# Two non-local attention layers with pooled keys and residuals, four images

A Trainium2 kernel in Tile, and a series of changes to it. Each change is traced through the code, then its result is given.

The kernel runs eight blocks, one per image and layer, and each block has nine pairs of two 512-query halves against 2304 pooled keys in 18 tiles. TensorE writes scores into two-bank tiles of tag "sc" (2 slots), ScalarE takes a shifted exponential, and TensorE accumulates the values, except the last pair's, into the single "av" tile, with rows 0-63 and 64-127 of the array working on different key halves. VectorE adds up the exponentials, and DMAs on the `nc.sync` and `nc.gpsimd` queues broadcast the reciprocals and, for most pairs, fold the sums and add the residual. Dependencies between accesses to a tile are tracked automatically, and a slot is reused once the earlier tile's last access is done. The last two pairs finish after the step loop, where a flag built from the sums chooses between the short ending and `general_blocks`, which recomputes everything.

## The inputs

The reference program's inputs, by name, type and shape:

~~~text
x: float32 [4, 128, 96, 96]
L0_conv_g_w: float32 [64, 128]
L0_conv_g_b: float32 [64]
L0_conv_theta_w: float32 [64, 128]
L0_conv_theta_b: float32 [64]
L0_conv_phi_w: float32 [64, 128]
L0_conv_phi_b: float32 [64]
L0_conv_W_w: float32 [128, 64]
L0_conv_W_b: float32 [128]
L0_conv_bn_gamma: float32 [128]
L0_conv_bn_beta: float32 [128]
L0_conv_bn_mean: float32 [128]
L0_conv_bn_var: float32 [128]
L1_conv_g_w: float32 [64, 128]
L1_conv_g_b: float32 [64]
L1_conv_theta_w: float32 [64, 128]
L1_conv_theta_b: float32 [64]
L1_conv_phi_w: float32 [64, 128]
L1_conv_phi_b: float32 [64]
L1_conv_W_w: float32 [128, 64]
L1_conv_W_b: float32 [128]
L1_conv_bn_gamma: float32 [128]
L1_conv_bn_beta: float32 [128]
L1_conv_bn_mean: float32 [128]
L1_conv_bn_var: float32 [128]
~~~

## The kernel

This version passes the check below. Parts that the changes do not touch are left out, as marked.

~~~python
from contextlib import ExitStack
import concourse.bass as bass
import concourse.tile as tile
from concourse import mybir
from concourse.bass import ts
from concourse.masks import make_identity
from concourse._compat import with_exitstack
F32 = mybir.dt.float32
I32 = mybir.dt.int32
AF = mybir.ActivationFunctionType
ALU = mybir.AluOpType
AX = mybir.AxisListType
PSUM = bass.MemoryType.PSUM
P = 128
B, C, CI, H, W = 4, 128, 64, 96, 96
HW = H * W
NK = (H // 2) * (W // 2)
QT = 512
NQ = HW // QT
KT = 128
NKT = NK // KT
GT = 6
CC = 4 * W
BN_EPS = 1e-5
PARAMS = ["g_w", "g_b", "theta_w", "theta_b", "phi_w", "phi_b", "W_w", "W_b",
          "bn_gamma", "bn_beta", "bn_mean", "bn_var"]
PT = 2 * QT
NP = HW // PT
KB = 2
NB = NKT // KB
FIRST = 7
NU = 4
UB = 3
UN = 4 * W
UK = UN // 4
TB = NKT // 2
STEPS = (8, 9, 11, 12, 14, 17, 20, 23)
THETAS = 6
CENTRED = (3, 6)
ALONE = (1, 10)
LOADS = (4, 12)
STORE = 3
DRAIN = 15
FOLDS = (8, 9, 11, 12, 15), (17, 18, 20, 21, 24)
LAST_FOLDS = (8, 9, 11, 12, 17)
HALVES = (11, 1)
KEPT = 13
TURN = 9
AHEAD = 14
NORM, PROJECT = (1, 11), (3, 13)
PREPARE = (1, 4, 10)
SQ = 32
EXPS = 5
WARM = (6, 3)
CYCLE = 2 * NB
ORDER = ((0, 0), (1, 0), (0, 1), (2, 0), (1, 1), (3, 0), (2, 1), (3, 1))
SHIFT = 35.0
SUM_MIN, SUM_MAX = 1e-20, 1e30
@with_exitstack
def shifted_blocks(ctx: ExitStack, tc: tile.TileContext, x: bass.AP, layers, out: bass.AP):
    nc = tc.nc
    const = ctx.enter_context(tc.tile_pool(name="const", bufs=1))
    prep = ctx.enter_context(tc.tile_pool(name="prep", bufs=1))
    xp = ctx.enter_context(tc.tile_pool(name="xp", bufs=3))
    kvp = ctx.enter_context(tc.tile_pool(name="kvp", bufs=2))
    work = ctx.enter_context(tc.tile_pool(name="work", bufs=2))
    rowp = ctx.enter_context(
        tc.tile_pool(name="rowp", bufs=2, space=bass.MemoryType.DRAM)
    )
    heldp = ctx.enter_context(
        tc.tile_pool(name="heldp", bufs=1, space=bass.MemoryType.DRAM)
    )
    ps_sc = ctx.enter_context(tc.tile_pool(name="ps_sc", bufs=2, space=PSUM))
    ps_av = ctx.enter_context(tc.tile_pool(name="ps_av", bufs=1, space=PSUM))
    ps_misc = ctx.enter_context(tc.tile_pool(name="ps_misc", bufs=2, space=PSUM))
# ... lines 76 to 78 left out
    kept = const.tile([P, UN], F32, name="kept")
    ident, first_rows, late_rows = (kept[:, ts(i, P)] for i in range(3))
    make_identity(nc, ident)
    eps = const.tile([P, 1], F32, name="eps")
    nc.vector.memset(eps, BN_EPS)
    flag = const.tile([1, 1], I32, name="flag")
    nshift = const.tile([P, 1], F32, name="nshift")
    nc.vector.memset(nshift, -SHIFT)
    ones = const.tile([P, CI], F32, name="ones")
    nc.vector.memset(ones, 1.0)
    notes = const.tile([P, len(ORDER) * NP, 2], F32, name="notes")
    nc.vector.memset(notes, 0.0)
    stage = const.tile([P, NK], F32, name="stage")
    pooled = const.tile([P, 2, UB * UK], F32, name="pooled")
    sums = [const.tile([P, 2, UN], F32, name=f"sums_{i}") for i in range(2)]
    parts = const.tile([P, SQ], F32, name="parts")
    nc.vector.memset(parts, 1.0)
    limits = const.tile([P, 2], F32, name="limits")
    for i, limit in enumerate((SUM_MAX, 1.0 / SUM_MIN)):
        nc.vector.memset(limits[:, i : i + 1], limit)
    def new_x(b):
        return xp.tile([C, HW], F32, tag="x", name=f"x_{b}")
    def load_part(b, xt, i, n):
        src = x[b].rearrange("c h w -> c (h w)")
        nc.sync.dma_start(out=xt[:, ts(i, HW // n)], in_=src[:, ts(i, HW // n)])
    def load_x(b, n=6):
        xt = new_x(b)
        for i in range(n):
            load_part(b, xt, i, n)
        return xt
    def as_row(src):
        return src.rearrange("(o c) -> o c", o=1)
    def transposed(src, rows, cols, name, ps=None):
        if ps is None:
            ps = ps_misc.tile([P, QT], F32, tag="misc", name=f"{name}_ps")
        nc.tensor.transpose(ps[:cols, :rows], src, ident[:rows, :rows])
        t = const.tile([cols, rows], F32, name=name)
        nc.vector.tensor_copy(t, ps[:cols, :rows])
        return t
    def turned(dst, src):
        squares = [(i, j) for i in range(src.shape[0] // SQ) for j in range(src.shape[1] // SQ)]
        def step(some):
            for i, j in some:
                nc.vector.transpose(dst[ts(j, SQ), ts(i, SQ)], src[ts(i, SQ), ts(j, SQ)])
        return [lambda n=n: step(squares[n : n + 4]) for n in range(0, len(squares), 4)]
    class Layer:
        def __init__(self, l, p):
            self.l, self.p, self.col = l, p, {}
        def load_gphi(self, engines):
            self.gphi_nat = prep.tile([2 * CI, C], F32, tag="gphi_nat", name=f"gphi_nat_{self.l}")
            for i, key in enumerate(("g", "phi")):
                engines[i].dma_start(out=self.gphi_nat[ts(i, CI), :], in_=self.p[f"{key}_w"])
        def load_theta(self, engine):
            self.theta_nat = prep.tile([CI, C], F32, tag="theta_nat", name=f"theta_nat_{self.l}")
            engine.dma_start(out=self.theta_nat, in_=self.p["theta_w"])
        def load_W(self, engine):
            self.W_nat = prep.tile([C, CI], F32, tag="W_nat", name=f"W_nat_{self.l}")
            engine.dma_start(out=self.W_nat, in_=self.p["W_w"])
            self.g_b = prep.tile([C, CI], F32, tag="g_b", name=f"g_b_{self.l}")
            engine.dma_start(out=self.g_b, in_=self.p["g_b"].partition_broadcast(C))
        def make_std(self):
            self.std = prep.tile([C, 1], F32, name=f"std_{self.l}")
            nc.scalar.activation(self.std, self.col["bn_var"], AF.Sqrt, bias=eps)
        def make_gphi(self):
            self.gphi = transposed(self.gphi_nat, 2 * CI, C, f"gphiT_{self.l}")
        def make_theta(self, ps=None):
            self.theta = transposed(self.theta_nat, CI, C, f"thetaT_{self.l}", ps=ps)
        def make_scale(self):
            nc.vector.reciprocal(self.inv, self.std)
            nc.vector.tensor_mul(self.inv, self.inv, self.col["bn_gamma"])
            nc.vector.tensor_scalar(self.W_bn, self.W_nat, self.inv, None, ALU.mult)
        def steps_gphi(self):
            self.gphi = const.tile([C, 2 * CI], F32, name=f"gphiT_{self.l}")
            return turned(self.gphi, self.gphi_nat)
        def steps_mixed(self):
            low, high = slice(0, CI), slice(CI, P)
            g, phi = slice(0, CI), slice(CI, 2 * CI)
            m = self.mixed = const.tile([P, 7, CI], F32, name=f"mixed_{self.l}")
            w, theta = self.gphi, self.theta
            sub, add = nc.vector.tensor_sub, nc.vector.tensor_add
            def crossed():
                nc.scalar.copy(m[low, 3, :], theta[high])
                nc.scalar.copy(m[high, 1:3, :], w[low].rearrange("p (i c) -> p i c", i=2))
                nc.scalar.copy(m[high, 5, :], theta[low])
# ... lines 163 to 175 left out
            def crossed_again():
                nc.scalar.copy(m[high, 6, :], m[low, 6, :])
                nc.scalar.copy(m[low, 0, :], m[high, 0, :])
            def last():
                add(m[high, 6, :], m[high, 6, :], w[high, phi])
            return [crossed, lower, upper, crossed_again, last]
        def steps_theta(self):
            self.theta = const.tile([C, CI], F32, name=f"thetaT_{self.l}")
            return turned(self.theta, self.theta_nat)
        def steps_W(self):
            self.W = const.tile([2 * CI, C], F32, name=f"WT_{self.l}")
            self.W_bn = prep.tile([C, CI], F32, tag="W_bn", name=f"W_bn_{self.l}")
            self.inv = prep.tile([C, 1], F32, name=f"inv_{self.l}")
            twice = lambda: nc.scalar.copy(self.W[CI:, :], self.W[:CI, :])
            return [self.make_scale] + turned(self.W[:CI, :], self.W_bn) + [twice, self.make_shift]
        def make_shift(self):
            nc.vector.tensor_mul(self.g_b, self.g_b, self.W_bn)
            through = prep.tile([C, 1], F32, name=f"through_{self.l}")
            nc.vector.tensor_reduce(through, self.g_b, AX.X, ALU.add)
            shift = const.tile([C, 1], F32, name=f"shift_{self.l}")
# ... lines 196 to 201 left out
    def columns(wanted, name, engine, rows=None):
        rows_given = rows
        if rows is None:
            rows = prep.tile([SQ, C], F32, name=f"rows_{name}")
# ... lines 206 to 216 left out
        def make(between=None):
            cols = const.tile([C, SQ if between is None else len(wanted)], F32, name=f"cols_{name}")
# ... lines 219 to 225 left out
    def two_banks(name):
        return [ps_misc.tile([P, QT], F32, tag="misc", name=f"{name}_{i}") for i in range(2)]
    def crosswise(part, take):
        def half(step):
            for c in range(2):
                for i in range(2):
                    out, lhsT, rhs = part(i, ts(i ^ step, CI), c)
                    nc.tensor.matmul(out, lhsT=lhsT, rhs=rhs, start=step == 0, stop=step == 1)
        return (lambda: half(0)), (lambda: half(1)), take
    class Block:
        def __init__(self, xt, w, store, name):
            self.xt, self.w, self.store, self.name = xt, w, store, name
            self.whole, self.gphi = False, stage
        def begin_keys(self):
            name = self.name
            self.phi = kvp.tile([P, NK], F32, tag="phi", name=f"phi_{name}")
            self.gT = kvp.tile([P, NKT, CI], F32, tag="gT", name=f"gT_{name}")
            self.centre = kvp.tile([P, 1], F32, tag="centre", name=f"centre_{name}")
            if not self.whole:
                self.thetas = rowp.tile([P, HW // 2], F32, tag="thetas", name=f"thetas_{name}")
        def keys_of(self, k, c, h):
            if self.whole:
                return self.phi[ts(h, CI), ts(2 * k + c, CI)]
            plane = h if k < TB else 1 - h
            return self.planes()[ts(h, CI), plane, ts(2 * (k % TB) + c, CI)]
        def planes(self):
            return self.phi.rearrange("p (i n) -> p i n", i=2)
        def chunk(self, k, rows):
            first, height, left, width = ((0, 8, 0, 64), (8, 8, 0, 64), (0, 16, 64, 32))[k % 3]
            first += k // 3 * 16
            pixels = self.xt[rows, :].rearrange("p (h w) -> p h w", w=W)
            return pixels[:, first : first + height, left : left + width]
        def pool(self, k, ps):
            w = self.chunk(k, slice(0, CI)).shape[2] // 2
            nc.vector.tensor_reduce(
                self.gphi[:, ts(k, KT)].rearrange("p (h w) -> p h w", w=w),
                ps.rearrange("p (h a w b) -> p h w a b", a=2, b=2, w=w),
                AX.XY,
                ALU.max,
            )
        def products(self, k, ps, upper=True, lower=True):
            pixels = self.chunk(k, slice(0, P))
            n = pixels.shape[1] // 2
            some = slice(0 if upper else n, 2 * n if lower else n)
            cols = slice(0 if upper else QT // 2, QT if lower else QT // 2)
            for c in range(2):
                nc.tensor.matmul(
                    ps[ts(c, CI), cols], lhsT=self.w.gphi[:, ts(c, CI)],
                    rhs=pixels[:, some, :], start=True, stop=True,
                )
        def banks(self, j):
            if j % 2 == 0:
                return two_banks(f"gphi_ps_{self.name}_{j}")
            ps = ps_sc.tile([P, PT], F32, tag="sc", name=f"gphi_ps_{self.name}_{j}")
            return [ps[:, ts(i, QT)] for i in range(2)]
        def pooled(self, j):
            pss = self.banks(j)
            for step in (self.products, self.pool):
                for i in range(2):
                    step(j * KB + i, pss[i])
        def pooled_first(self):
            pss = self.banks(0) + self.banks(1)
            self.products(0, pss[0])
            self.products(2, pss[2], lower=False)
            self.pool(0, pss[0])
            self.products(1, pss[1])
            self.pool(1, pss[1])
            self.products(2, pss[2], upper=False)
            self.products(3, pss[3])
            return pss[2:]
        def chunks(self, j):
            pss = two_banks(f"gphi_ps_{self.name}_{j}")
            def part(i, rows, c):
                return (
                    pss[i][ts(c, CI), :], self.w.gphi[rows, ts(c, CI)],
                    self.chunk(j * KB + i, rows),
                )
            def take():
                for i in range(2):
                    self.pool(j * KB + i, pss[i])
            return crosswise(part, take)
        def centring(self, n):
            centre, gphi = self.centre, self.gphi
            nc.vector.tensor_reduce(centre[CI:, :], gphi[CI:, : n * KT], AX.X, ALU.add)
            nc.vector.tensor_scalar(
                centre[CI:, :], centre[CI:, :], -1.0 / (n * KT), None, ALU.mult
            )
        def centred(self, keys):
            nc.scalar.activation(
                self.phi[CI:, keys], self.gphi[CI:, keys], AF.Identity, bias=self.centre[CI:, :]
            )
        def copied(self, keys):
            nc.scalar.copy(self.phi[:CI, keys], self.phi[CI:, keys])
        def batch(self, j):
            self.centred(ts(j, KB * KT))
            self.copied(ts(j, KB * KT))
        def square(self, i, k):
            tiles = ts(i, GT)
            g = self.gphi[:CI, :].rearrange("p (t k) -> p t k", k=KT)
            for c in range(CI // 32):
                nc.vector.transpose(
                    self.gT[ts(k, 32), tiles, ts(c, 32)], g[ts(c, 32), tiles, ts(k, 32)]
                )
    class Unit:
# ... lines 330 to 339 left out
        def columns(self, j):
            return ts(UB * self.u + j, UN)
        def pixels(self, j, rows, u=None):
            halves = self.blk.xt[rows, :].rearrange("p (c n) -> p c n", c=2)
            return halves[:, :, ts(UB * (self.u if u is None else u) + j, UN)]
# ... lines 345 to 347 left out
            def load(dst, src):
                return lambda: nc.sync.dma_start(out=dst(), in_=src())
            def add(dst, src):
                return lambda: nc.gpsimd.dma_start(out=dst(), in_=src(), accum_op=ALU.add)
            def x(j, rows):
                return lambda: self.pixels(j, rows)
            def of(tile, rows):
                return lambda: tile[rows]
# ... lines 356 to 381 left out
        def mixed(self, rows, i):
            return self.blk.w.mixed[rows, i, :]
        def shared(self):
            low, high = slice(0, CI), slice(CI, P)
            self.both(
                (self.mixed(low, 0), sums[1][low]), (self.mixed(high, 0), self.pixels(0, high))
            )
        def shared_sum(self):
            nc.scalar.copy(self.s[:, 5, :], self.B)
            nc.scalar.copy(kept, self.A)
        def second(self):
            low, high = slice(0, CI), slice(CI, P)
            self.both(
# ... lines 395 to 397 left out
        def second_sum(self):
            nc.vector.tensor_add(self.s[:, 3, :], self.s[:, 4, :], self.B)
# ... lines 400 to 405 left out
        def third_sum(self):
            first = self.s[:, 5, :] if self.opens else kept
            nc.vector.tensor_add(self.s[:, 5, :], first, self.A)
            nc.vector.tensor_sub(self.s[:, 2, :], self.s[:, 1, :], self.B)
            nc.vector.tensor_add(self.s[:, 3, :], self.s[:, 3, :], self.s[:, 2, :])
# ... lines 411 to 417 left out
        def fourth_sum(self):
            nc.vector.tensor_add(self.s[:, 1, :], self.s[:, 1, :], self.A)
            nc.vector.tensor_add(self.s[:, 5, :], self.s[:, 0, :], self.B)
        def fifth(self):
            low, high = slice(0, CI), slice(CI, P)
            self.both(
                (self.mixed(low, 2), sums[0][low]), (self.blk.w.gphi[high, CI:], sums[0][high])
            )
        def fifth_sum(self):
            nc.vector.tensor_sub(self.s[:, 1, :], self.s[:, 1, :], self.A)
            nc.vector.tensor_sub(self.s[:, 2, :], self.B, self.s[:, 2, :])
            nc.vector.tensor_sub(self.s[:, 0, :], self.s[:, 0, :], self.B)
            nc.vector.tensor_sub(self.s[:, 3, :], self.s[:, 2, :], self.s[:, 4, :])
        def sixth(self):
            low, high = slice(0, CI), slice(CI, P)
            self.both(
                (self.mixed(low, 3), sums[0][low]), (self.mixed(high, 3), self.pixels(1, high))
            )
# ... lines 436 to 447 left out
        def seventh(self):
            low, high = slice(0, CI), slice(CI, P)
            self.both((self.mixed(low, 5), sums[0][low]), (self.mixed(high, 5), sums[1][high]))
# ... lines 451 to 457 left out
        def eighth(self):
            low, high = slice(0, CI), slice(CI, P)
            self.both((self.mixed(low, 6), sums[0][low]), (self.mixed(high, 6), sums[0][high]))
        def eighth_sum(self):
            nc.vector.tensor_sub(self.s[:, 4, :], self.s[:, 4, :], self.A)
            nc.vector.tensor_sub(self.s[:, 0, :], self.s[:, 0, :], self.A)
            nc.vector.tensor_add(self.s[:, 0, :], self.s[:, 0, :], self.B)
            self.put_theta(1, 4)
        def put_theta(self, j, i):
            nc.sync.dma_start(out=self.blk.thetas[:, self.columns(j)], in_=self.s[:, i, :])
        def pool(self, side, j, i):
            nc.vector.tensor_reduce(
                pooled[:, side, ts(j, UK)].rearrange("p (h w) -> p h w", w=W // 2),
                self.s[:, i, :].rearrange("p (h a w b) -> p h w a b", a=2, b=2, w=W // 2),
                AX.XY,
                ALU.max,
            )
# ... lines 475 to 481 left out
        def centring(self):
            centre = self.blk.centre
            nc.vector.tensor_reduce(centre[:CI, :], pooled[:CI, 1, :], AX.X, ALU.add)
            nc.vector.tensor_scalar(
                centre[:CI, :], centre[:CI, :], -1.0 / (UB * UK), None, ALU.mult
            )
        def spread(self):
# ... lines 489 to 494 left out
            for h in range(2):
                nc.scalar.copy(dst[ts(1 - h, CI), 1], dst[ts(h, CI), 0])
        def square(self, side):
            src = pooled[ts(side, CI), 0, :].rearrange("p (b k) -> p b k", k=32)
            for c in range(CI // 32):
                nc.vector.transpose(
                    self.blk.gT[ts(self.u, 32), ts(side, TB), ts(c, 32)], src[ts(c, 32)]
                )
    class Pair:
        def __init__(self, blk, p, number):
            self.blk, self.p, self.number = blk, p, number
            self.name = f"{blk.name}_{p}"
            self.es, self.avs = {}, None
        def runs(self, full):
            if self.blk.whole:
                return full[:, ts(self.p, PT)].rearrange("p (r n) -> p r n", r=2)
            return full.rearrange("p (r n) -> p r n", r=2)[:, :, ts(self.p, QT)]
        def theta(self, ps):
            for h in range(2):
                nc.tensor.matmul(
                    ps[ts(h, CI), :], lhsT=self.blk.w.theta,
                    rhs=self.runs(self.blk.xt)[:, h, :], start=True, stop=True,
                )
        def load_theta(self):
            self.th = work.tile([P, QT], F32, tag="theta", name=f"theta_{self.name}", bufs=3)
            nc.sync.dma_start(out=self.th, in_=self.blk.thetas[:, ts(self.p, QT)])
        def theta_alone(self):
# ... lines 522 to 530 left out
            def take():
                self.take_theta(pss[0])
                nc.vector.tensor_add(self.th, self.th, pss[1])
            return make, take
        def take_theta(self, ps):
            self.th = work.tile([P, QT], F32, tag="theta", name=f"theta_{self.name}", bufs=3)
            nc.scalar.activation(self.th, ps, AF.Identity, bias=self.blk.w.col["theta_b"])
        def scores(self, k):
            ps = ps_sc.tile([P, PT], F32, tag="sc", name=f"sc_{self.name}_{k}")
            for i in range(4):
                h, c = i % 2, i // 2
                nc.tensor.matmul(
                    ps[ts(c, CI), ts(h, QT)], lhsT=self.blk.keys_of(k, c, h),
                    rhs=self.th[ts(h, CI), :], start=True, stop=True,
                )
            e = kept_exp(self.number, k)
            if e is None:
                e = work.tile([P, PT], F32, tag="exp", name=f"exp_{self.name}_{k}", bufs=EXPS)
            nc.scalar.activation(e, ps, AF.Exp, bias=nshift)
            self.es[k] = e
        def add_up(self, k):
            e = self.es[k]
            if k == 1:
                self.sum = work.tile([P, PT], F32, tag="sum", name=f"sum_{self.name}")
                nc.vector.tensor_add(self.sum, self.es[0], e)
            elif k > 1:
                nc.vector.tensor_add(self.sum, self.sum, e)
        def values(self, k):
            if k == 0:
                self.av = ps_av.tile([P, PT], F32, tag="av", name=f"av_{self.name}")
            e = self.es[k]
            for h in range(2):
                for r in range(2):
                    nc.tensor.matmul(
                        self.av[ts(h, CI), ts(r, QT)], lhsT=self.blk.gT[ts(r, CI), k, :],
                        rhs=e[ts(r, CI), ts(h, QT)],
                        start=(k == 0), stop=(k == NKT - 1),
                    )
            if k == NKT - 1:
                self.halves = work.tile([P, PT], F32, tag="halves", name=f"halves_{self.name}")
                nc.scalar.copy(self.halves, self.av)
        def last_values(self, i, keys):
            if i == 0 and not self.avs:
                self.avs = two_banks(f"av_{self.name}")
            for k in keys:
                for h in range(2):
                    nc.tensor.matmul(
                        self.avs[i][ts(h, CI), : QT // 2], lhsT=self.blk.gT[:, k, :],
                        rhs=self.es[k][:, ts(2 * i + h, QT // 2)],
                        start=(k == 0), stop=(k == NKT - 1),
                    )
        def folds(self):
            low, high, n = slice(0, CI), slice(CI, P), QT // 2
            quads = [(i, i ^ 1, i % 2) for i in range(P // SQ)]
            folded = lambda: self.sum[:, :n]
            def cross():
                self.turned = work.tile(
                    [P, QT], F32, tag="turned", name=f"turned_{self.name}", bufs=1
                )
                nc.sync.dma_start(out=self.turned[low], in_=self.sum[high, :QT])
                nc.sync.dma_start(out=self.turned[high], in_=self.sum[low, QT:])
            def add():
                for h in range(2):
                    nc.gpsimd.dma_start(
                        out=self.turned[ts(h, CI)], in_=self.sum[ts(h, CI), ts(h, QT)],
                        accum_op=ALU.add,
                    )
            def cross_again():
                for i, j, k in quads:
                    nc.sync.dma_start(
                        out=folded()[ts(i, SQ)], in_=self.turned[ts(j, SQ), ts(k, n)]
                    )
            def add_again():
                for i, j, k in quads:
                    nc.gpsimd.dma_start(
                        out=folded()[ts(i, SQ)], in_=self.turned[ts(i, SQ), ts(k, n)],
                        accum_op=ALU.add,
                    )
            def turn():
                turned, m = self.turned[:, :n], n // SQ
                nc.vector.transpose(turned, folded())
                nc.vector.tensor_reduce(
                    parts[:, :m], turned.rearrange("p (b k) -> p b k", k=SQ), AX.X, ALU.add
                )
                both = work.tile([P, 2, SQ], F32, tag="both", name=f"both_{self.name}", bufs=1)
                nc.vector.transpose(both[:, 0, :], parts)
                nc.vector.reciprocal(both[:, 1, :], both[:, 0, :])
                nc.vector.tensor_reduce(notes[:, self.number, :], both, AX.X, ALU.add)
                if self.number == late:
                    self.rc = work.tile([P, PT], F32, tag="sum", name=f"rc_{self.name}")[:, :QT]
                else:
                    self.rc = self.halves[:, QT:]
                row = rowp.tile([2, QT], F32, tag="row", name=f"row_{self.name}")
                for i in range(P // SQ):
                    nc.sync.dma_start(
                        out=row[i // 2 : i // 2 + 1, ts(i % 2, n)].rearrange(
                            "o (b k) -> o b k", k=SQ
                        ),
                        in_=both[i * SQ : i * SQ + m, 1, :],
                    )
                for h in range(2):
                    nc.sync.dma_start(
                        out=self.rc[ts(h, CI), :],
                        in_=row[h : h + 1, :].to_broadcast([CI, QT]),
                    )
            return cross, add, cross_again, add_again, turn
        def turn(self, h):
            if h == 0:
                self.turned = work.tile(
                    [P, QT], F32, tag="turned", name=f"turned_{self.name}", bufs=1
                )
            nc.vector.transpose(self.turned, self.sum[:, ts(h, QT)])
            nc.vector.tensor_reduce(
                parts[:, ts(h, QT // SQ)],
                self.turned.rearrange("p (b k) -> p b k", k=SQ), AX.X, ALU.add,
            )
        def invert(self):
            four = late_rows[:SQ, :].rearrange("p (k q) -> p k q", q=SQ)
            both = work.tile([P, 2, SQ], F32, tag="both", name=f"both_{self.name}", bufs=1)[:SQ]
            for k in range(P // SQ):
                nc.vector.transpose(four[:, k, :], parts[ts(k, SQ), :])
            nc.vector.tensor_reduce(
                both[:, 0, :], four.rearrange("p k q -> p q k"), AX.X, ALU.add
            )
            nc.vector.reciprocal(both[:, 1, :], both[:, 0, :])
            nc.vector.tensor_reduce(notes[:SQ, self.number, :], both, AX.X, ALU.add)
            self.halves = work.tile([P, PT], F32, tag="halves", name=f"halves_{self.name}")
            self.y, self.rc = (self.halves[:, ts(i, QT)] for i in range(2))
            row = rowp.tile([2, QT], F32, tag="row", name=f"row_{self.name}")
            nc.sync.dma_start(
                out=row.rearrange("h (b k) -> (h b) k", k=SQ), in_=both[:, 1, :]
            )
            for h in range(2):
                nc.sync.dma_start(
                    out=self.rc[ts(h, CI), :].rearrange("p (r n) -> p r n", r=2),
                    in_=row[:, ts(h, QT // 2)].unsqueeze(0).to_broadcast([CI, 2, QT // 2]),
                )
        def add_halves(self):
            self.y = self.halves[:, :QT]
            if self.number < late:
                nc.gpsimd.dma_start(out=self.y, in_=self.halves[:, QT:], accum_op=ALU.add)
            else:
                nc.vector.tensor_add(self.y, self.y, self.halves[:, QT:])
        def normalise(self):
            nc.vector.tensor_mul(self.y, self.y, self.rc)
        def multiply(self):
            if self.number < late:
                self.pss = two_banks(f"W_ps_{self.name}")
            else:
                ps = ps_sc.tile([P, PT], F32, tag="sc", name=f"W_ps_{self.name}")
                self.ps, self.pss = ps, [ps[:, ts(h, QT)] for h in range(2)]
            for c in range(2):
                for h in range(2):
                    nc.tensor.matmul(
                        self.pss[h][ts(c, CI), :], lhsT=self.blk.w.W[ts(h, CI), ts(c, CI)],
                        rhs=self.y[ts(h, CI), :], start=True, stop=True,
                    )
        def add(self):
            here = self.runs(self.blk.xt)
            if self.number < late:
                for h in range(2):
                    nc.scalar.activation(
                        self.halves[:, ts(h, QT)], self.pss[h], AF.Identity,
                        bias=self.blk.w.shift,
                    )
                nc.gpsimd.dma_start(
                    out=here, in_=self.halves.rearrange("p (r n) -> p r n", r=2),
                    accum_op=ALU.add,
                )
            else:
                for h in range(2):
                    dst = here[:, h, :]
                    nc.vector.scalar_tensor_tensor(
                        dst, self.pss[h], self.blk.w.shift, dst, op0=ALU.add, op1=ALU.add
                    )
                self.put()
        def put(self):
            if self.blk.store is not None:
                parts = [slice(0, 2)] if self.number < late - 5 else [slice(0, 1), slice(1, 2)]
                there, here = self.runs(self.blk.store), self.runs(self.blk.xt)
                for r in parts:
                    nc.sync.dma_start(out=there[:, r, :], in_=here[:, r, :])
        def scale(self, i):
            some = ts(i, QT // 2)
            nc.vector.tensor_mul(self.y[:, some], self.avs[i][:, : QT // 2], self.rc[:, some])
        def multiply_half(self, i, ps):
            n = QT // 2
            for c in range(2):
                for h in range(2):
                    nc.tensor.matmul(
                        ps[ts(c, CI), h * QT : h * QT + n],
                        lhsT=self.blk.w.W[ts(h, CI), ts(c, CI)],
                        rhs=self.y[ts(h, CI), ts(i, n)], start=True, stop=True,
                    )
            return ps.rearrange("p (r n) -> p r n", r=2)[:, :, :n]
        def add_half(self, i, ps):
            here, there = (self.runs(t)[:, i, :] for t in (self.blk.xt, self.blk.store))
            halves = here.rearrange("p (r n) -> p r n", r=2)
            nc.vector.scalar_tensor_tensor(
                halves, ps, self.blk.w.shift, halves, op0=ALU.add, op1=ALU.add
            )
            nc.sync.dma_start(out=there, in_=here)
    def thetas(both):
        pss = two_banks(f"theta_ps_{both[0].name}")
        def part(i, rows, c):
            pair = both[i]
            return (
                pss[i][ts(c, CI), :], pair.blk.w.theta[rows, :],
                pair.runs(pair.blk.xt[rows, :])[:, c, :],
            )
        def take():
            for i in range(2):
                both[i].take_theta(pss[i])
        return crosswise(part, take)
    ws = [Layer(l, p) for l, p in enumerate(layers)]
    ws[0].load_gphi((nc.scalar, nc.sync))
    xs = {0: load_x(0, 12)}
    ws[0].load_theta(nc.scalar)
    first_cols = columns(
        [(ws[0], "theta_b"), (ws[0], "bn_var"), (ws[1], "bn_var")], "first", nc.scalar,
        first_rows[:SQ, :],
    )
# ... lines 753 to 759 left out
    for b, l in ORDER:
        store = out[b].rearrange("c h w -> c (h w)") if l else None
        blocks.append(Block(None, ws[l], store, f"{b}_{l}"))
    def set_x(n):
        blocks[n].xt = xs[ORDER[n][0]]
    def begin(n):
        blocks[n].begin_keys()
    pairs = [Pair(blk, p, n * NP + p) for n, blk in enumerate(blocks) for p in range(NP)]
    total = len(pairs) * NB
    warm = ps_av.tile([P, PT], F32, tag="av", name="warm_ps")
    idle = nc.const_aps.tensor(1.0, (P, P), F32)
    def busy(n):
        for i in range(n):
            nc.tensor.matmul(warm[:, :P], lhsT=idle, rhs=idle, start=True, stop=True)
    set_x(0)
    blocks[0].whole = True
    begin(0)
    b0 = blocks[0]
    busy(WARM[0])
    ws[0].make_gphi()
    busy(WARM[1])
    for step in ws[0].steps_theta():
        step()
    first_cols(late_rows[:, :SQ])
    second_batch = b0.pooled_first()
    b0.centring(KB)
    b0.batch(0)
    for j in range(1, FIRST):
        if j == 1:
            for i in range(KB):
                b0.pool(KB + i, second_batch[i])
        else:
            b0.pooled(j)
        if j == 3:
            th = ps_sc.tile([P, PT], F32, tag="sc", name="theta_ps_0")[:, :QT]
            pairs[0].theta(th)
            pairs[0].take_theta(th)
        if j >= GT // KB:
            b0.square(0, j - GT // KB)
        if j < FIRST - 1:
            b0.batch(j)
        if j == 1:
            for w in ws:
                w.make_std()
            nc.scalar.preload_act_table(AF.Exp)
    xs[1] = load_x(1)
    after = {8: [other_cols]}
    for i, step in enumerate(ws[0].steps_mixed()):
        after[3 + i] = after.get(3 + i, []) + [step]
    for i, step in enumerate(ws[0].steps_W()):
        after[(10, 11, 12, 13, 17)[i]] = [step]
    after[9] = [lambda: ws[1].load_gphi((nc.sync, nc.sync)), lambda: ws[1].load_theta(nc.sync)]
    after[17] += [lambda: ws[1].load_W(nc.sync)]
    steps = [lambda i=i: late_steps("gphi", i) for i in range(4)]
    steps += [lambda i=i: late_steps("theta", i) for i in range(2)]
    steps += [lambda i=i: late_steps("mixed", i) for i in range(5)]
    steps += [lambda i=i: late_steps("W", i) for i in range(5)]
    made = {}
    def late_steps(what, i):
        if i == 0:
            made[what] = getattr(ws[1], f"steps_{what}")()
        made[what][i]()
    for i, step in enumerate(steps):
        after[CYCLE + i // len(PREPARE) * CYCLE + PREPARE[i % len(PREPARE)]] = [step]
    keys = {4 * j: (0, FIRST + j) for j in range(NB - FIRST)}
    squares = {k: [(1, k)] for k in range(4)} | {5: [(2, k) for k in range(4)]}
    stages, tails = {}, {}
    def later(t, step):
        tails.setdefault(t, []).append(step)
    for n in range(1, len(blocks)):
        first = (n - 1) * NP * NB // CYCLE * CYCLE
        later(first, lambda n=n: set_x(n))
        later(first + STEPS[3], lambda n=n: begin(n))
        for u in range(NU):
            unit, cycle = Unit(blocks[n], u), first + u * CYCLE
            for i, t in enumerate(STEPS):
                if i == 0 and not unit.opens:
                    continue
# ... lines 838 to 845 left out
    }
    late = len(pairs) - 2
    base, spares = total - CYCLE, []
    def kept_exp(number, k):
        first, stop = {late - 1: (KEPT, NKT), late: (0, KEPT), late + 1: (0, NKT)}.get(
            number, (0, 0)
        )
        if not first <= k < stop:
            return None
        if not spares:
# ... lines 856 to 867 left out
    for t in range(total):
# ... lines 869 to 921 left out
        if t in CENTRED:
            b0.batch(FIRST + CENTRED.index(t))
        for n, k in valued.get(t, []):
            pairs[n].values(k)
        for i, pair in enumerate(gone):
            if s == NORM[i]:
                pair.normalise()
        for i, pair in enumerate((even, gone[1] if gone else None)):
            if pair and s == HALVES[i] and pair.number < late:
                pair.add_halves()
        for i, k in squares.get(t, []):
            b0.square(i, k)
        for step in tails.pop(t, []):
            step()
        for step in after.pop(t, []):
            step()
    assert not after and not tails
    def check():
        good = const.tile([P, 2], F32, name="good")
        nc.vector.tensor_reduce(good, notes.rearrange("p n w -> p w n"), AX.X, ALU.add)
        nc.vector.tensor_tensor(good, good, limits, op=ALU.is_le)
        nc.vector.tensor_reduce(parts[:, :1], good, AX.X, ALU.add)
        four = late_rows[:SQ, :].rearrange("p (k q) -> p k q", q=SQ)
        for k in range(P // SQ):
            nc.vector.transpose(four[:, k, :], parts[ts(k, SQ), :])
        nc.vector.tensor_reduce(good[:1, :1], late_rows[:1, :], AX.X, ALU.add)
        nc.vector.tensor_scalar(flag, good[:1, :1], 2 * P - 0.5, None, ALU.is_lt)
    even, odd = pairs[late:]
    for h in range(2):
        odd.turn(h)
    odd.invert()
    even.add_halves()
    even.normalise()
    check()
    odd.last_values(0, range(NKT))
    odd.last_values(1, range(TURN))
    even.multiply()
    odd.last_values(1, range(TURN, AHEAD))
    even.add()
    banks = [
        pool.tile([P, PT], F32, tag=tag, name=f"W_ps_{odd.name}_{i}")
        for i, (pool, tag) in enumerate(((ps_av, "av"), (ps_sc, "sc")))
    ]
    bad = nc.values_load(flag[0:1, 0:1])
    with tc.If(bad > 0) as found:
        general_blocks(
            tc, x, layers, out, heldp, spares, stage, sums, banks + [even.ps],
            [odd.avs[0], even.pss[1]],
        )
    with found.Else():
        odd.last_values(1, range(AHEAD, NKT))
        odd.scale(0)
        first = odd.multiply_half(0, banks[0])
        odd.scale(1)
        second = odd.multiply_half(1, banks[1])
        odd.add_half(0, first)
        odd.add_half(1, second)
def general_blocks(tc: tile.TileContext, x: bass.AP, layers, out: bass.AP, heldp, images_on_chip,
                   stage, sums, wide, narrow):
    nc = tc.nc
    n_blocks = 2 * B
    image, more = images_on_chip
    keys, phi, e, eT = (more[:, ts(i, NK)] for i in range(4))
    phi = phi[:CI, :]
    eT = eT.rearrange("p (k q) -> p k q", q=P)
    used = [0]
    def take(src, *shape):
        n = 1
        for m in shape[1:]:
            n *= m
        used[0] += n
        return src[: shape[0], used[0] - n : used[0]]
    gT = take(stage, P, NKT * CI).rearrange("p (k c) -> p k c", c=CI)
    ident, xt, th, y = (take(stage, n, P) for n in (P, P, CI, CI))
    part = take(stage, C, CC)
    best = take(stage, P, CC // 4)
    cols, tops, eps, inv, shift, top, total = (
        take(stage, P, n) for n in (7, len(wide), 1, 1, 1, 1, 1)
    )
    used[0] = 0
    flat = sums[0].rearrange("p i n -> p (i n)")
    nats = [take(flat, P, C) for _ in range(2)]
    W_nat = take(flat, C, CI)
    used[0] = 0
    flat = sums[1].rearrange("p i n -> p (i n)")
    squares = [take(flat, P, P) for _ in range(3)]
    make_identity(nc, ident)
    nc.gpsimd.memset(eps, BN_EPS)
    def copy(dst, src):
        nc.gpsimd.dma_start(out=dst, in_=src)
    images = heldp.tile([B, C, HW], F32, name="images")
# ... lines 1013 to 1015 left out
    weights = heldp.tile([n_blocks, at[-1], C], F32, name="weights")
    others = heldp.tile([n_blocks, at[-1], C], F32, name="others")
    waiting = heldp.tile([B, C, HW], F32, name="waiting")
    def rows(some, i, j=0, n=None):
        n = n_rows[i] - j if n is None else n
        return weights[some, at[i] + j : at[i] + j + n, :]
    for l, p in enumerate(layers):
        some = slice(l * B, (l + 1) * B)
        def keep(dst, src):
            copy(dst, src.unsqueeze(0).to_broadcast([B, *src.shape]))
# ... lines 1026 to 1033 left out
    def turned(src, nrows, ncols, dst):
        ps = narrow[0]
        nc.tensor.transpose(ps[:ncols, :nrows], src, ident[:nrows, :nrows])
        nc.scalar.copy(dst[:ncols, :nrows], ps[:ncols, :nrows])
        return dst[:ncols, :nrows]
    first = slice(0, 1)
    with tc.For_i(0, n_blocks, 1):
# ... lines 1041 to 1054 left out
        WT = turned(W_nat, C, CI, squares[2])
# ... lines 1056 to 1116 left out
    copy(out.rearrange("b c h w -> b c (h w)"), images)
def nonlocal_blocks(tc: tile.TileContext, x: bass.AP, layers, out: bass.AP):
    shifted_blocks(tc, x, layers, out)
_INS = ["x"] + [f"L{l}_conv_{p}" for l in range(2) for p in PARAMS]
_OUTS = [((B, C, H, W), "float32")]
def kernel(**inputs):
# ... lines 1123 to 1129 left out
    for name in _INS:
        a = _np.ascontiguousarray(inputs[name])
        arrays[f"in_{name}_dram"] = a
        args[name] = nc.dram_tensor(f"in_{name}_dram", a.shape, _mybir.dt.from_np(a.dtype), kind="ExternalInput").ap()
    outs = []
    for i, (shape, dtype) in enumerate(_OUTS):
        dt = _mybir.dt.from_np(_np.dtype(dtype))
        outs.append(nc.dram_tensor(f"out_{i}_dram", shape, dt, kind="ExternalOutput").ap())
# ... lines 1138 to 1144 left out
~~~

## The check

Each version is built for the chip and then run in the instruction-level simulator with its race detector on. The run must end, and the outputs must be finite and agree with the reference within bounds. A version can fail by a data race (a PSUM bank conflict among them), a semaphore race, a deadlock, NaN or inf, wrong values, a read of memory that it has not written, or a refusal by the build. The simulator fills memory that was never written with NaN and refuses most reads of bytes that still belong to an earlier tile. Tile gives a tile its slot at its first write; tiles of one tag take their slots in the order in which the code first writes them, while other ready work may be reordered; a deadlock over slots is found when the kernel is built.

## Change 1, to the kernel above

~~~diff
--- before.py
+++ after.py
@@ -713,22 +713,30 @@
         def scale(self, i):
             some = ts(i, QT // 2)
             nc.vector.tensor_mul(self.y[:, some], self.avs[i][:, : QT // 2], self.rc[:, some])
-        def multiply_half(self, i, ps):
+        def multiply_half(self, i, places, alone=None):
             n = QT // 2
             for c in range(2):
                 for h in range(2):
                     nc.tensor.matmul(
-                        ps[ts(c, CI), h * QT : h * QT + n],
+                        places[h][ts(c, CI), :],
                         lhsT=self.blk.w.W[ts(h, CI), ts(c, CI)],
-                        rhs=self.y[ts(h, CI), ts(i, n)], start=True, stop=True,
-                    )
-            return ps.rearrange("p (r n) -> p r n", r=2)[:, :, :n]
-        def add_half(self, i, ps):
+                        rhs=self.y[ts(h, CI), ts(i, n)], start=True, stop=h != alone,
+                    )
+        def add_half(self, i, ps, halves):
+            here = self.runs(self.blk.xt)[:, i, :].rearrange("p (r n) -> p r n", r=2)[:, halves]
+            nc.vector.scalar_tensor_tensor(
+                here, ps, self.blk.w.shift, here, op0=ALU.add, op1=ALU.add
+            )
+        def add_last(self, ps):
+            here = self.runs(self.blk.xt)[:, 1, QT // 2 :]
+            for c in range(2):
+                nc.tensor.matmul(
+                    ps[ts(c, CI), :], lhsT=eye[ts(c, CI), :], rhs=here[ts(c, CI), :],
+                    start=False, stop=True,
+                )
+            nc.scalar.activation(here, ps, AF.Identity, bias=self.blk.w.shift)
+        def put_half(self, i):
             here, there = (self.runs(t)[:, i, :] for t in (self.blk.xt, self.blk.store))
-            halves = here.rearrange("p (r n) -> p r n", r=2)
-            nc.vector.scalar_tensor_tensor(
-                halves, ps, self.blk.w.shift, halves, op0=ALU.add, op1=ALU.add
-            )
             nc.sync.dma_start(out=there, in_=here)
     def thetas(both):
         pss = two_banks(f"theta_ps_{both[0].name}")
@@ -821,6 +829,11 @@
         made[what][i]()
     for i, step in enumerate(steps):
         after[CYCLE + i // len(PREPARE) * CYCLE + PREPARE[i % len(PREPARE)]] = [step]
+    eye = prep.tile([2 * CI, C], F32, tag="gphi_nat", name="eye")[:, :CI]
+    def make_eye():
+        for h in range(2):
+            make_identity(nc, eye[ts(h, CI), :])
+    after[max(after) + 1] = [make_eye]
     keys = {4 * j: (0, FIRST + j) for j in range(NB - FIRST)}
     squares = {k: [(1, k)] for k in range(4)} | {5: [(2, k) for k in range(4)]}
     stages, tails = {}, {}
@@ -960,22 +973,27 @@
     even.add()
     banks = [
         pool.tile([P, PT], F32, tag=tag, name=f"W_ps_{odd.name}_{i}")
-        for i, (pool, tag) in enumerate(((ps_av, "av"), (ps_sc, "sc")))
+        for i, (pool, tag) in enumerate(((ps_av, "av"), (ps_sc, "sc"), (ps_sc, "sc")))
     ]
+    first = banks[0].rearrange("p (r n) -> p r n", r=2)[:, :, : QT // 2]
+    second = [ps[:, : QT // 2] for ps in banks[1:]]
     bad = nc.values_load(flag[0:1, 0:1])
     with tc.If(bad > 0) as found:
         general_blocks(
-            tc, x, layers, out, heldp, spares, stage, sums, banks + [even.ps],
-            [odd.avs[0], even.pss[1]],
+            tc, x, layers, out, heldp, spares, stage, sums, banks,
+            [odd.avs[0], banks[2][:, QT:]],
         )
     with found.Else():
         odd.last_values(1, range(AHEAD, NKT))
         odd.scale(0)
-        first = odd.multiply_half(0, banks[0])
+        odd.multiply_half(0, [first[:, h, :] for h in range(2)])
         odd.scale(1)
-        second = odd.multiply_half(1, banks[1])
-        odd.add_half(0, first)
-        odd.add_half(1, second)
+        odd.multiply_half(1, second, 1)
+        odd.add_last(second[1])
+        odd.add_half(0, first, slice(0, 2))
+        odd.put_half(0)
+        odd.add_half(1, second[0].unsqueeze(1), slice(0, 1))
+        odd.put_half(1)
 def general_blocks(tc: tile.TileContext, x: bass.AP, layers, out: bass.AP, heldp, images_on_chip,
                    stage, sums, wide, narrow):
     nc = tc.nc
~~~

The change splits the last half's projection over separate banks, adds part of the residual through an identity matmul, and replaces `even.ps` in the fallback's arguments. Two things are to be checked: whether `even.ps` has no access left that would keep `banks[2]` from its "sc" slot, and whether `add_last` accumulates onto the open `second[1]` group using an `eye` written after `gphi_nat`'s last reader.

`even.add()` reads `even.pss` with two `scalar_tensor_tensor` calls, and the fallback's call now passes `banks` and `banks[2][:, QT:]` where `even.ps` and `even.pss[1]` stood. `banks[1]` and `banks[2]` therefore fit the two "sc" slots once those reads are done.

`eye` shares the one "gphi_nat" slot. Layer 1's four `steps_gphi` read `gphi_nat_1` at steps 19, 22, 28 and 37, and `max(after) + 1` is 110, so the write comes later. In `multiply_half(1, second, 1)` the matmul with `c = 0`, `h = 1` uses `W[64:128]` and opens partitions 0-63 of `second[1]`. `add_last` with `c = 0` continues that group with `eye[0:64]`.

Stationary operands at partitions 64 and 0 are different row tiles, which the array runs concurrently. The Trainium skill's page "PSUM — Partial Sum Buffer" says such writes to one bank and quadrant collide unless software orders them. Only two `c = 1` matmuls stand between; neither makes TensorE wait for its earlier write. At 256 columns a chip reports a collision too.

Verdict: it fails with a data race.

Result: the version failed with a data race.

~~~text
PsumBankConflict: PSUM bank conflict (core 0): PE WRITE(W_ps_3_1_8_2_21886) and the earlier PE WRITE(W_ps_3_1_8_2_21886) both use PSUM bank 0, partitions 0-31, and nothing orders them: the earlier instruction is PE instruction #11588 and engine PE is only synchronized with PE instructions through #11582. PSUM collision: two Tensor Engine matmuls from different row tiles (stationary operands at SBUF partitions 64 and 0, tiling mode 64x64) write the same PSUM bank quadrant (partitions 0-63 and 0-63) without ordering. The PE array runs different row tiles of one tiling mode concurrently; on trn2 this is NRT error 1004 (PSUM_COLLISION) at 4 or more fp32 columns per matmul and silently wrong sums at 1-2 columns. Order the two with a semaphore wait, or put them on different banks. (neuron-cc's scheduler fences such pairs, in a pass concourse does not run; Tile serializes the accesses to each PSUM bank.)
[cut]
~~~

## Change 2, to the kernel above

~~~diff
--- before.py
+++ after.py
@@ -667,10 +667,7 @@
                 )
         def add_halves(self):
             self.y = self.halves[:, :QT]
-            if self.number < late:
-                nc.gpsimd.dma_start(out=self.y, in_=self.halves[:, QT:], accum_op=ALU.add)
-            else:
-                nc.vector.tensor_add(self.y, self.y, self.halves[:, QT:])
+            nc.gpsimd.dma_start(out=self.y, in_=self.halves[:, QT:], accum_op=ALU.add)
         def normalise(self):
             nc.vector.tensor_mul(self.y, self.y, self.rc)
         def multiply(self):
~~~

The change has `add_halves` use the accumulating `nc.gpsimd` DMA for every pair, including `late`, in place of the vector add. Two things are to be checked: whether the `late` pair's `rc` lies outside `halves[:, QT:]`, so that the DMA's source stays intact, and whether the DMA is ordered after the copy into `halves` and before `normalise` reads `y`.

In `folds`, the pair with `self.number == late` gets `self.rc = work.tile([P, PT], F32, tag="sum", ...)[:, :QT]`, while `halves` is a tile of tag "halves". The broadcast DMAs that fill `rc` therefore leave `halves[:, QT:]` alone. The new DMA reads columns 512-1023 and accumulates into columns 0-511, both F32, with each element named once. The source is intact and does not overlap the destination.

`nc.scalar.copy(self.halves, self.av)` at `k == NKT - 1` writes all 1024 columns. `even.add_halves()` follows, then `even.normalise()`, whose `tensor_mul` reads and writes `self.y`. All three touch the same columns of one tile, so the DMA waits for the copy and the multiply waits for the DMA's full completion. Accumulation belongs on the `nc.gpsimd` queue by the Trainium skill's page "DMA: Bandwidth & Descriptors", and that queue issues it.

Only `even` changes path: the step loop calls `add_halves` under `pair.number < late`, and `odd.invert()` sets its own `y`. The sum is the one the vector add formed.

Verdict: it passes the check.

Result: the version passed the check.

## Change 3, to the kernel above

~~~diff
--- before.py
+++ after.py
@@ -29,6 +29,7 @@
 KB = 2
 NB = NKT // KB
 FIRST = 7
+TURNED = {3: (0,), 4: (1,), 6: (2, 3)}
 NU = 4
 UB = 3
 UN = 4 * W
@@ -283,7 +284,7 @@
             for step in (self.products, self.pool):
                 for i in range(2):
                     step(j * KB + i, pss[i])
-        def pooled_first(self):
+        def pooled_first(self, between):
             pss = self.banks(0) + self.banks(1)
             self.products(0, pss[0])
             self.products(2, pss[2], lower=False)
@@ -291,6 +292,7 @@
             self.products(1, pss[1])
             self.pool(1, pss[1])
             self.products(2, pss[2], upper=False)
+            between()
             self.products(3, pss[3])
             return pss[2:]
         def chunks(self, j):
@@ -561,8 +563,9 @@
             e = self.es[k]
             for h in range(2):
                 for r in range(2):
+                    c, bank = (h ^ r, h) if self.number == late else (h, r)
                     nc.tensor.matmul(
-                        self.av[ts(h, CI), ts(r, QT)], lhsT=self.blk.gT[ts(r, CI), k, :],
+                        self.av[ts(c, CI), ts(bank, QT)], lhsT=self.blk.gT[ts(r, CI), k, :],
                         rhs=e[ts(r, CI), ts(h, QT)],
                         start=(k == 0), stop=(k == NKT - 1),
                     )
@@ -617,7 +620,7 @@
                 nc.vector.reciprocal(both[:, 1, :], both[:, 0, :])
                 nc.vector.tensor_reduce(notes[:, self.number, :], both, AX.X, ALU.add)
                 if self.number == late:
-                    self.rc = work.tile([P, PT], F32, tag="sum", name=f"rc_{self.name}")[:, :QT]
+                    self.rc = work.tile([P, PT], F32, tag="sum", name=f"rc_{self.name}")
                 else:
                     self.rc = self.halves[:, QT:]
                 row = rowp.tile([2, QT], F32, tag="row", name=f"row_{self.name}")
@@ -629,9 +632,11 @@
                         in_=both[i * SQ : i * SQ + m, 1, :],
                     )
                 for h in range(2):
+                    out = self.rc[ts(h, CI), :]
+                    if self.number == late:
+                        out = self.rc[:, ts(h, QT)]
                     nc.sync.dma_start(
-                        out=self.rc[ts(h, CI), :],
-                        in_=row[h : h + 1, :].to_broadcast([CI, QT]),
+                        out=out, in_=row[h : h + 1, :].to_broadcast([out.shape[0], QT])
                     )
             return cross, add, cross_again, add_again, turn
         def turn(self, h):
@@ -679,6 +684,13 @@
             else:
                 ps = ps_sc.tile([P, PT], F32, tag="sc", name=f"W_ps_{self.name}")
                 self.ps, self.pss = ps, [ps[:, ts(h, QT)] for h in range(2)]
+                for h in range(2):
+                    for c in range(2):
+                        nc.tensor.matmul(
+                            self.pss[h][ts(c, CI), :], lhsT=self.blk.w.W[:, ts(c, CI)],
+                            rhs=self.y[:, ts(h, QT)], start=True, stop=True,
+                        )
+                return
             for c in range(2):
                 for h in range(2):
                     nc.tensor.matmul(
@@ -781,7 +793,11 @@
     for step in ws[0].steps_theta():
         step()
     first_cols(late_rows[:, :SQ])
-    second_batch = b0.pooled_first()
+    th = []
+    def first_theta():
+        th.append(ps_sc.tile([P, PT], F32, tag="sc", name="theta_ps_0")[:, :QT])
+        pairs[0].theta(th[0])
+    second_batch = b0.pooled_first(first_theta)
     b0.centring(KB)
     b0.batch(0)
     for j in range(1, FIRST):
@@ -790,12 +806,11 @@
                 b0.pool(KB + i, second_batch[i])
         else:
             b0.pooled(j)
-        if j == 3:
-            th = ps_sc.tile([P, PT], F32, tag="sc", name="theta_ps_0")[:, :QT]
-            pairs[0].theta(th)
-            pairs[0].take_theta(th)
-        if j >= GT // KB:
-            b0.square(0, j - GT // KB)
+        if j == 1:
+            pairs[0].take_theta(th[0])
+        if j in TURNED:
+            for k in TURNED[j]:
+                b0.square(0, k)
         if j < FIRST - 1:
             b0.batch(j)
         if j == 1:
@@ -950,7 +965,7 @@
     for h in range(2):
         odd.turn(h)
     odd.invert()
-    even.add_halves()
+    even.y = even.halves
     even.normalise()
     check()
     odd.last_values(0, range(NKT))
~~~

The change gives the `late` pair a query-per-bank layout contracted over all partitions, and moves the first theta and the first squares. Two things are to be checked: whether `values`, `rc`, `normalise` and `multiply` agree on that layout, with `W` holding its rows twice, and whether the earlier `theta_ps_0` and the `TURNED` squares respect the "sc" slots and the pooled tiles they read.

`c, bank = (h ^ r, h)` puts query half `h` in bank `h`, its two key halves in the two partition halves. Each bank's two row tiles are also different column tiles, writing partitions 0-63 and 64-127; the Trainium skill's page "PSUM — Partial Sum Buffer" lets different column tiles write disjoint partitions of one bank at the same time. `even.y = even.halves` keeps all 1024 columns, and `self.rc[:, ts(h, QT)]` carries row `h` on 128 partitions, so `normalise` scales each query by its own reciprocal. `twice` copies `W[:CI, :]` into `W[CI:, :]`, so contracting `W[:, ts(c, CI)]` with `y[:, ts(h, QT)]` adds both key halves under equal weights into `pss[h]`.

`self.banks(1)` takes one "sc" slot and `theta_ps_0` the other. At `j == 1` the two `pool` calls finish the first and `take_theta` the second, so the tiles of `j` 3 and 5 find both free.

`square(0, k)` reads key tiles 0-5, pooled in `j` 0, 1 and 2. `TURNED` runs `k` 0 at 3, 1 at 4, and 2 and 3 at 6: after the data exists and before the step loop uses `gT`.

Verdict: it passes the check.

Result: the version passed the check.

## Change 4, on top of change 3

~~~diff
--- before.py
+++ after.py
@@ -563,9 +563,8 @@
             e = self.es[k]
             for h in range(2):
                 for r in range(2):
-                    c, bank = (h ^ r, h) if self.number == late else (h, r)
                     nc.tensor.matmul(
-                        self.av[ts(c, CI), ts(bank, QT)], lhsT=self.blk.gT[ts(r, CI), k, :],
+                        self.av[ts(h, CI), ts(r, QT)], lhsT=self.blk.gT[ts(r, CI), k, :],
                         rhs=e[ts(r, CI), ts(h, QT)],
                         start=(k == 0), stop=(k == NKT - 1),
                     )
@@ -620,7 +619,7 @@
                 nc.vector.reciprocal(both[:, 1, :], both[:, 0, :])
                 nc.vector.tensor_reduce(notes[:, self.number, :], both, AX.X, ALU.add)
                 if self.number == late:
-                    self.rc = work.tile([P, PT], F32, tag="sum", name=f"rc_{self.name}")
+                    self.rc = work.tile([P, PT], F32, tag="sum", name=f"rc_{self.name}")[:, :QT]
                 else:
                     self.rc = self.halves[:, QT:]
                 row = rowp.tile([2, QT], F32, tag="row", name=f"row_{self.name}")
@@ -632,11 +631,9 @@
                         in_=both[i * SQ : i * SQ + m, 1, :],
                     )
                 for h in range(2):
-                    out = self.rc[ts(h, CI), :]
-                    if self.number == late:
-                        out = self.rc[:, ts(h, QT)]
                     nc.sync.dma_start(
-                        out=out, in_=row[h : h + 1, :].to_broadcast([out.shape[0], QT])
+                        out=self.rc[ts(h, CI), :],
+                        in_=row[h : h + 1, :].to_broadcast([CI, QT]),
                     )
             return cross, add, cross_again, add_again, turn
         def turn(self, h):
@@ -684,13 +681,6 @@
             else:
                 ps = ps_sc.tile([P, PT], F32, tag="sc", name=f"W_ps_{self.name}")
                 self.ps, self.pss = ps, [ps[:, ts(h, QT)] for h in range(2)]
-                for h in range(2):
-                    for c in range(2):
-                        nc.tensor.matmul(
-                            self.pss[h][ts(c, CI), :], lhsT=self.blk.w.W[:, ts(c, CI)],
-                            rhs=self.y[:, ts(h, QT)], start=True, stop=True,
-                        )
-                return
             for c in range(2):
                 for h in range(2):
                     nc.tensor.matmul(
@@ -965,7 +955,7 @@
     for h in range(2):
         odd.turn(h)
     odd.invert()
-    even.y = even.halves
+    even.add_halves()
     even.normalise()
     check()
     odd.last_values(0, range(NKT))
~~~

The change restores the `late` pair's original `values`, `rc`, `multiply` and `add_halves` while keeping the earlier first theta and the `TURNED` schedule. Two things are to be checked: whether every place that handles the `late` pair's layout is restored consistently, and whether `theta_ps_0` is read by `take_theta` before a later "sc" tile needs its slot.

`values` writes `self.av[ts(h, CI), ts(r, QT)]` for every pair again: the partition half is the query half, the bank is the key half. `even.add_halves()` takes the vector branch, as number 70 is not below `late`, and adds bank 1 to bank 0, leaving 512 columns in `y`. `rc` is `[:, :QT]` again, with row `h` in `self.rc[ts(h, CI), :]`, so each partition half is scaled by its own queries. With the inner loop and its `return` gone, `multiply` falls through to the shared loop and contracts `W[ts(h, CI), ts(c, CI)]` with `y[ts(h, CI), :]` into `pss[h]`. All five places agree.

`pooled_first` writes the tile of `self.banks(1)` and then, in `between()`, `theta_ps_0`; these are the two "sc" slots. At `j == 1` `b0.pool` reads the first to its end, and `take_theta(th[0])` reads the second. The next "sc" tiles come from `self.banks(3)` and `self.banks(5)`, which take those slots in turn. Each earlier tile has had its last read by then.

Verdict: it passes the check.

Result: the version passed the check.

## Change 5, on top of change 3

~~~diff
--- before.py
+++ after.py
@@ -563,9 +563,8 @@
             e = self.es[k]
             for h in range(2):
                 for r in range(2):
-                    c, bank = (h ^ r, h) if self.number == late else (h, r)
                     nc.tensor.matmul(
-                        self.av[ts(c, CI), ts(bank, QT)], lhsT=self.blk.gT[ts(r, CI), k, :],
+                        self.av[ts(h, CI), ts(r, QT)], lhsT=self.blk.gT[ts(r, CI), k, :],
                         rhs=e[ts(r, CI), ts(h, QT)],
                         start=(k == 0), stop=(k == NKT - 1),
                     )
@@ -672,10 +671,7 @@
                 )
         def add_halves(self):
             self.y = self.halves[:, :QT]
-            if self.number < late:
-                nc.gpsimd.dma_start(out=self.y, in_=self.halves[:, QT:], accum_op=ALU.add)
-            else:
-                nc.vector.tensor_add(self.y, self.y, self.halves[:, QT:])
+            nc.gpsimd.dma_start(out=self.y, in_=self.halves[:, QT:], accum_op=ALU.add)
         def normalise(self):
             nc.vector.tensor_mul(self.y, self.y, self.rc)
         def multiply(self):
~~~

The change restores the original placement in `values` for the `late` pair and makes `add_halves` always use the accumulating DMA. Two things are to be checked: whether each bank of `even.halves` holds only the queries that `multiply` contracts over all partitions and `rc` scales, and whether the `late` pair's two partial results are summed exactly once, given the assignment `even.y = even.halves`.

With the restored indices, `even.halves` holds query half 0 in partitions 0-63 and query half 1 in partitions 64-127 of both banks, and bank `r` holds the part from key half `r`. `multiply` for `late` still contracts `W[:, ts(c, CI)]` with `y[:, ts(h, QT)]` over 128 partitions, and `W` repeats its rows. So `pss[h]` receives query half 0 plus query half 1, both from key half `h` only. `rc[:, ts(h, QT)]` scales all 128 partitions by query half `h`'s reciprocals, which are foreign to one of the two.

The new `add_halves` body does not reach this pair. The step loop calls it under `pair.number < late`, where the DMA was already the path, and the tail assigns `even.y = even.halves` instead. The two key halves of a query stay in separate banks and are added zero times.

`late` is 70, pair 7 of block (3, 1). `add` puts these mixtures on pixels 3584-4095 and 8192-8703 of image 3 and stores them. `check` sees only the sums, so it does not catch them.

Verdict: it gives wrong values.

Result: the version gave wrong values.

~~~text
output 0 (4, 128, 96, 96): relative error 1.469e+08 (under 2e-2 is asked for); farthest at (3, 120, 89, 6): -299396300800.0 for -7.633771896362305
~~~

## Change 6, on top of change 4

~~~diff
--- before.py
+++ after.py
@@ -826,6 +826,11 @@
         made[what][i]()
     for i, step in enumerate(steps):
         after[CYCLE + i // len(PREPARE) * CYCLE + PREPARE[i % len(PREPARE)]] = [step]
+    eye = prep.tile([2 * CI, C], F32, tag="gphi_nat", name="eye")[:, :CI]
+    def make_eye():
+        for h in range(2):
+            make_identity(nc, eye[ts(h, CI), :])
+    after[max(after) + 1] = [make_eye]
     keys = {4 * j: (0, FIRST + j) for j in range(NB - FIRST)}
     squares = {k: [(1, k)] for k in range(4)} | {5: [(2, k) for k in range(4)]}
     stages, tails = {}, {}
@@ -965,8 +970,10 @@
     even.add()
     banks = [
         pool.tile([P, PT], F32, tag=tag, name=f"W_ps_{odd.name}_{i}")
-        for i, (pool, tag) in enumerate(((ps_av, "av"), (ps_sc, "sc")))
+        for i, (pool, tag) in enumerate(((ps_av, "av"), (ps_sc, "sc"), (ps_sc, "sc")))
     ]
+    first = banks[0].rearrange("p (r n) -> p r n", r=2)[:, :, : QT // 2]
+    second = [ps[:, : QT // 2] for ps in banks[1:]]
     bad = nc.values_load(flag[0:1, 0:1])
     with tc.If(bad > 0) as found:
         general_blocks(
~~~

The change adds an identity tile `eye` under tag "gphi_nat", a third wide PSUM tile in `banks`, and the views `first` and `second`. Two things are to be checked: whether `banks[1]`, `banks[2]` and `even.ps` can all be served by two "sc" slots given the accesses inside `general_blocks`, and whether `eye` is first written only after the last reader of `gphi_nat`.

`ps_sc` has `bufs=2`. `even.multiply()` writes `even.ps` into one slot, and the call still passes it on, as `wide[3]` by `banks + [even.ps]` and as `narrow[1]` by `even.pss[1]`. As `narrow[1]` it lives on into the fallback's `tc.For_i(0, n_blocks, 1)`, whose 8 trips come back to the same tiles. `banks[1]`, which is `wide[1]`, takes the second slot, and the `Else` uses it again in `odd.multiply_half(1, banks[1])` and `odd.add_half(1, second)`.

`banks[2]` is `wide[2]`. Its first write in the fallback asks for a third slot. One slot opens after the fallback is through with `even.ps`, the other after the `Else` has read `banks[1]`, and both lie behind the write that waits. With 2 slots and 3 live tiles no order exists.

`eye` is not where this breaks. Layer 1's `steps_gphi` read `gphi_nat_1` at steps 19, 22, 28 and 37, while `after[max(after) + 1]` is step 110, so the single "gphi_nat" slot is free when `make_eye` writes.

Verdict: it deadlocks.

Result: the version deadlocked.

~~~text
DeadlockException: Deadlock detected!
Tile W_ps_3_1_8_2_21886 (needed by I-22008, InstMatmult from kernel.py::1095) is waiting for a slot of tag 'sc' of pool 'ps_sc' (bufs=2); all of that tag's slots are held by W_ps_3_1_7_21865, W_ps_3_1_8_1_21885.
If the tiles on a line above must be live at the same time, raise bufs= for their tag or give some of them another tag.
  line 1151, in kernel: with _tile.TileContext(nc) as tc:
~~~
